# A change to a kernel

A Trainium2 kernel in raw Bass. Each change is traced through the code before it is run; then its result is given, and at the end why.

## The kernel

This version passes the check below. Parts that the changes do not touch are left out, as marked.

~~~python
from contextlib import ExitStack
import concourse.bass as bass
from concourse import mybir
F32 = mybir.dt.float32
F32R = mybir.dt.float32r
ALU = mybir.AluOpType
ACT = mybir.ActivationFunctionType
AX_X = mybir.AxisListType.X
P = 128
BATCH, SEQ, DM = 4, 256, 512
TOK = BATCH * SEQ
MT = TOK // P
# ... lines 13 to 24 left out
NHEAD, HP, NG, NS = 128, 64, 8, 128
DI1 = NHEAD * HP
PAIRS = DI1 // P // NG
# ... lines 28 to 31 left out
C_ID, C_MASK, C_BLK, C_INV, C_ONE = 0, 128, 256, 320, 321
C_N = 322
class Chain:
    def __init__(self, eng, sem, base=0):
        self.eng, self.sem, self.base, self.n = eng, sem, base, 0
# ... lines 37 to 40 left out
    def wait(self, n=None):
# ... lines 42 to 49 left out
def build(nc, I, out):
    with ExitStack() as top:
        sems = {}
        def sem(name):
            if name not in sems:
                sems[name] = top.enter_context(nc.semaphore(name))
            return sems[name]
        def scope():
            return ExitStack()
        def sb(ctx, name, shape, dt=F32):
            return ctx.enter_context(nc.sbuf_tensor(name, shape, dt))
# ... lines 61 to 73 left out
        def norm_stage(tag, x, o, load_x, xT, rms, keep, quant=False):
            with scope() as c:
# ... lines 76 to 97 left out
                with nc.Block() as block:
# ... lines 99 to 192 left out
                    def _(act):
# ... lines 194 to 196 left out
                        if rms:
                            act.wait_ge(s_var, v0 + rounds + 1)
                            act.activation(sd[:], qs[:, :, 0], ACT.Sqrt, bias=eps[:, 2:3],
                                           scale=1.0 / DM).then_inc(s_sd, 1)
# ... lines 201 to 203 left out
                        for m in range(MT):
# ... lines 205 to 207 left out
                            if rms:
                                for k in range(KD):
                                    i = act.activation(hi[:, k, :], src[:, k, :], ACT.Copy, scale=nw[:, k:k + 1])
                            else:
                                i = act.activation(hi, src, ACT.Copy)
# ... lines 213 to 301 left out
def scan_in_proj(nc, sem, sb, banks, I, xT, xc, sz):
    with ExitStack() as c:
# ... lines 304 to 310 left out
        s_tab, s_w = sem("ip_tab"), [sem("ip_w0"), sem("ip_w1")]
# ... lines 312 to 314 left out
        with nc.Block() as block:
            @block.sync
            def _(sp):
                sp.dma_start(cw[:], I["conv_w0"]).then_inc(s_tab, 16)
                sp.dma_start(cb[:], I["conv_b0"]).then_inc(s_tab, 16)
                with sp.Fori(0, CD // 2) as i:
                    for q in range(2):
                        sp.wait_ge(s_lo, i * 2 + (q + 1))
                        sp.dma_start(ws[q][:], rows3(I["w_in0"][bass.ds(i * 2 + q, 1)])).then_inc(s_w[q], 16)
            @block.gpsimd
            def _(pool):
                pool.sem_inc(s_lo, 2)
                with pool.Fori(0, CD // 2) as i:
                    for q in range(2):
                        pool.wait_ge(s_w[q], i * 16 + 16)
# ... lines 330 to 380 left out
def scan_params(nc, sem, sb, banks, I, xc, dt, cst, eps, bc_dram):
    with ExitStack() as c:
        R = RNK + 2 * NST
# ... lines 384 to 399 left out
        with nc.Block() as block:
# ... lines 401 to 444 left out
            def _(act):
# ... lines 446 to 450 left out
                for h in range(NH):
                    t = slice(h * HALF, (h + 1) * HALF)
                    act.wait_ge(s_ss, h + 1)
                    act.activation(sd[:, t], pq[h][0:R, :], ACT.Sqrt, bias=eps[0:R, 1:2],
                                   scale=cst[0:R, C_INV:C_INV + 1]).then_inc(s_sd, 1)
# ... lines 456 to 463 left out
                for k in range(CD):
                    act.activation(dt[:, k, :], dt[:, k, :], ACT.Exp, scale=-1.0).then_inc(s_act, 1)
# ... lines 466 to 468 left out
def selective_scan(nc, sem, sb, banks, I, xc, dt, ident, bc_dram):
    RA = 4
    with ExitStack() as c:
# ... lines 472 to 505 left out
        with nc.Block() as block:
# ... lines 507 to 521 left out
            def _(act):
# ... lines 523 to 525 left out
                act.activation(na[:], al[:], ACT.Copy, scale=-1.0).then_inc(s_a, 1)
                act.wait_ge(s_a, 2)
                act.wait_ge(s_z, RA)
                for half in range(NH):
                    t = slice(half * HALF, (half + 1) * HALF)
                    def decay(k, n):
# ... lines 532 to 534 left out
                        act.activation(da[n % RA][:].rearrange("p (b t) -> p b t", t=SEQ)[:, :, 1:],
                                       src[:, :, 1:], ACT.Exp,
                                       scale=na[:, bass.ds(k, 1), n:n + 1].rearrange("p a n -> p (a n)")
                                       ).then_inc(s_da, 1)
                    def copied(k):
# ... lines 540 to 542 left out
                        act.activation(us[:], u[:], ACT.Copy).then_inc(s_us, 1)
                    def diag(k):
                        act.activation(dg[:], ident, ACT.Copy, scale=dd[:, bass.ds(k, 1)]).then_inc(s_dg, 1)
                    def body(k, last):
# ... lines 547 to 554 left out
                        act.activation(xc[:, bass.ds(k, 1), t], yb[:].unsqueeze(1), ACT.Copy).then_inc(s_fin, 1)
# ... lines 556 to 640 left out
def scan_out_proj(nc, sem, sb, banks, I, xc, sz, o):
    with ExitStack() as c:
# ... lines 643 to 648 left out
        s_w, s_o, s_c, s_y, s_hi, s_lo, s_wh, s_wl = (sem("op_w_in"), sem("op_mm"), sem("op_copied"), sem("op_y"),
                                                      sem("op_hi"), sem("op_lo"), sem("op_w_hi"), sem("op_w_lo"))
        with nc.Block() as block:
            @block.sync
            def _(sp):
                for k in range(CD):
                    sp.dma_start(wo[:, k, :], I["w_out0"][:, k, :]).then_inc(s_w, 16)
            @block.gpsimd
            def _(pool):
                pool.wait_ge(s_w, 16 * CD)
# ... lines 659 to 674 left out
            def _(act):
                for k in range(CD):
                    if k == 0:
                        act.wait_ge(s_w, 16 * CD)
                    act.activation(wh[:, k, :], wo[:, k, :], ACT.Copy).then_inc(s_wh, 1)
                    act.wait_ge(s_y, k + 1)
                    act.activation(yh[k][:], xc[:, k, :], ACT.Copy).then_inc(s_hi, 1)
                for m in range(MT):
                    act.wait_ge(s_o, CD + m)
                    act.activation(o[:, m, :], ob[m][:], ACT.Copy).then_inc(s_c, 1)
# ... lines 685 to 699 left out
def experts(nc, sem, sb, banks, I, xT, o, ident):
    with ExitStack() as c:
# ... lines 702 to 718 left out
        s_w, s_b, s_hi, s_lo = sem("ex_w_in"), sem("ex_b_in"), sem("ex_hi"), sem("ex_lo")
# ... lines 720 to 724 left out
        with nc.Block() as block:
            @block.sync
            def _(sp):
                sp.dma_start(ws[:], I["w_ex"]).then_inc(s_w, 16)
# ... lines 729 to 734 left out
            def _(act):
                act.wait_ge(s_w, 16)
                for k in range(KD):
                    act.activation(wh[:, k, :], ws[:, k, :], ACT.Copy).then_inc(s_hi, 1)
# ... lines 739 to 742 left out
                for m in range(MT):
                    act.wait_ge(s_t, m + 1)
                    act.activation(hT[:, m * P:(m + 1) * P], pb[m % 4][:, 0:P], ACT.Copy).then_inc(s_hT, 1)
# ... lines 746 to 819 left out
def mixer_steps(nc, sem, sb, banks, I, xT, cst, eps, acs_dram, dtT):
    ident = cst[:, C_ID:C_ID + P]
    with ExitStack() as c:
# ... lines 823 to 842 left out
        with nc.Block() as block:
# ... lines 844 to 856 left out
                pool.wait_ge(s_go, 1)
                pool.memset(go[:].rearrange("p (b t) -> p b t", t=SEQ)[:, :, 0:1], 0.0).then_inc(s_go, 1)
            @block.tensor
            def _(pe):
                pe.wait_ge(s_lo, 1)
                for h in range(NH):
                    t = slice(h * HALF, (h + 1) * HALF)
                    for k in range(KD):
                        i = mm3(pe, pd[h][:], (wh[:, k, :], wl[:, k, :]), (xT[0][:, k, t], xT[1][:, k, t]),
                                k == 0, k == KD - 1)
                    i.then_inc(s_p, 1)
                pe.wait_ge(s_dt, 1)
                for m in range(MT):
                    i = pe.transpose(pt[m // 4][:, (m % 4) * P:(m % 4 + 1) * P], dt[:, m * P:(m + 1) * P], ident)
                    if m % 4 == 3:
                        i.then_inc(s_t, 1)
            @block.scalar
            def _(act):
                act.wait_ge(s_in, 48)
                act.activation(wh[:], ws[:], ACT.Copy).then_inc(s_hi, 1)
                for h in range(NH):
                    t = slice(h * HALF, (h + 1) * HALF)
                    act.wait_ge(s_p, h + 1)
                    act.activation(ab[:, t], pd[h][:], ACT.Abs, bias=db[:, 0:1]).then_inc(s_act, 1)
                    act.activation(rl[:, t], pd[h][:], ACT.Relu, bias=db[:, 0:1]).then_inc(s_act, 1)
                act.wait_ge(s_act, 4)
                act.activation(ab[:], ab[:], ACT.Exp, scale=-1.0).then_inc(s_act, 1)
                act.activation(al[:], al[:], ACT.Exp).then_inc(s_act, 1)
                act.wait_ge(s_act, 6)
                act.activation(na[:], al[:], ACT.Copy, scale=-1.0).then_inc(s_act, 1)
                act.activation(ab[:], ab[:], ACT.Ln, bias=eps[:, 3:4]).then_inc(s_act, 1)
            @block.vector
            def _(dve):
                dve.wait_ge(s_in, 48)
                dve.wait_ge(s_hi, 1)
                dve.tensor_tensor(wl[:], ws[:], wh[:].bitcast(F32), ALU.subtract).then_inc(s_lo, 1)
                dve.wait_ge(s_act, 8)
                dve.tensor_tensor(dt[:], ab[:], rl[:], ALU.add).then_inc(s_dt, 1)
                dve.wait_ge(s_dt, 1)
                ch = Chain(dve, s_ch)
                ch.link(dve.tensor_scalar(da[:], dt[:], na[:, 0:1], None, ALU.mult))
                dve.wait_ge(s_go, 2)
                dve.tensor_tensor_scan(acs[:], go[:], da[:], 0.0, ALU.mult, ALU.add).then_inc(s_acs, 1)
                dve.wait_ge(s_acs, 1)
                dve.tensor_copy(ah[:], acs[:]).then_inc(s_rows, 1)
                dve.wait_ge(s_rows, 1)
                dve.tensor_tensor(alo[:], acs[:], ah[:].bitcast(F32), ALU.subtract).then_inc(s_rows, 1)
                for h in range(2):
                    dve.wait_ge(s_t, 1 + h)
                    ch.link(dve.tensor_copy(dtT[:, 4 * h:4 * h + 4, :], pt[h][:].rearrange("p (m t) -> p m t", t=P)))
def mixer_groups(nc, sem, sb, banks, I, xT, acc, cst, eps, acs_dram, dtT):
    ident = cst[:, C_ID:C_ID + P]
    BLK = 3 * P
    NPAIR = NG * PAIRS
    PS = PAIRS + 1
    NSTEP = NG * PS
    RING = PAIRS + 3
    U = 2 * BATCH
    CONVS = 4 + 2 * PAIRS
    def is_bc(s):
        return s % PS == 0
    def pair_of(s):
        return s // PS * PAIRS + s % PS - 1
    def step_of(p):
        return p // PAIRS * PS + p % PAIRS + 1
    def conv_n(s, j):
        return s // PS * CONVS + (j if is_bc(s) else 4 + 2 * (s % PS - 1) + j)
    def turned_pair(s):
        return pair_of(s - 1) if s and not is_bc(s - 1) else None
    def out_tiles(s):
        g, r = divmod(s, PS)
        return [(g - 1, 2 * (r - 1)), (g - 1, 2 * (r - 1) + 1)] if g and s < NSTEP and 1 <= r <= 4 else []
    def new_out_weights(s):
        g, r = divmod(s, PS)
        return [g * PAIRS + 2 * (r - 5) + i for i in range(2)] if s < NSTEP and r >= 5 else []
    def ring_runs(g):
        first = g * PAIRS % RING
        n = min(PAIRS, RING - first)
        return [(0, n, first)] + ([(n, PAIRS, 0)] if n < PAIRS else [])
    with ExitStack() as c:
# ... lines 937 to 943 stand in the diff
        yh0 = sb(c, "mg_yh", [P, PAIRS, P], F32R)
        yl0 = sb(c, "mg_yl", [P, PAIRS, P], F32R)
        cbt = sb(c, "mg_cb", [P, BATCH, BLK])
        hT = [sb(c, f"mg_hT{i}", [P, TOK]) for i in range(2)]
        sg = [sb(c, f"mg_sg{i}", [P, TOK]) for i in range(2)]
        hc = sb(c, "mg_hc", [P, MT, P])
        sq = sb(c, "mg_sq", [P, HALF])
        ssq = sb(c, "mg_ssq", [P, TOK])
        mm = [sb(c, f"mg_m{i}", [P, BLK]) for i in range(4)]
        idr = sb(c, "mg_idr", [P, P], F32R)
        mask = sb(c, "mg_mask", [P, P], F32R)
        lr = sb(c, "mg_lr", [P, 2, HALF], F32R)
        cw = sb(c, "mg_cw", [P, NPAIR + 2 * NG, TAPS])
        cbias = sb(c, "mg_cbias", [P, NPAIR + 2 * NG])
        dp = sb(c, "mg_dp", [P, NPAIR])
        gn = sb(c, "mg_gn", [P, NPAIR])
        sd = sb(c, "mg_sd", [P, MT])
        rs = sb(c, "mg_rs", [P, MT])
        pb = banks(c, "mg_pb", 3)
        gb = banks(c, "mg_gb", 2)
        tb, = banks(c, "mg_tb", 1)
        py = banks(c, "mg_py", 2)
        cb_bank = (gb[0], py[0], py[1], gb[1])
        def as_y(w):
            return w[:].rearrange("p k n -> p (k n)").rearrange("p (q t) -> p q t", t=P)
        yh = [yh0[:], as_y(wh[0])]
        yl = [yl0[:], as_y(wl[0])]
        def y_buf(g, m):
            return m % 2 if g == NG - 1 else 0
        s_tab, s_const = sem("mg_tab"), sem("mg_const")
        s_w, s_wo, s_row = sem("mg_w"), sem("mg_wo"), [sem("mg_row0"), sem("mg_row1")]
        s_hi, s_lo, s_proj = sem("mg_hi"), sem("mg_lo"), sem("mg_proj")
        s_tap, s_ch, s_cv, s_silu, s_gt = (sem("mg_tap"), sem("mg_dve"), sem("mg_conv"), sem("mg_silu"),
                                           sem("mg_gate"))
        s_t, s_hc, s_seg, s_e, s_m = (sem("mg_turned"), sem("mg_hc_ready"), sem("mg_seg"), sem("mg_exp"),
                                      sem("mg_m_ready"))
        s_y, s_y1, s_y2, s_sqt, s_sq = (sem("mg_y_mm"), sem("mg_y1"), sem("mg_y2"), sem("mg_sq_tmp"),
                                        sem("mg_sq_sum"))
        s_cb, s_cbe, s_ss, s_sd, s_rs = (sem("mg_cb_mm"), sem("mg_cb_copied"), sem("mg_ss"), sem("mg_sd"),
                                         sem("mg_rs"))
        s_yh, s_yl, s_wog, s_wgl, s_out, s_acc = (sem("mg_yh"), sem("mg_yl"), sem("mg_wog_ready"),
                                                  sem("mg_wogl_ready"), sem("mg_out"), sem("mg_acc"))
        def conv_dst(s, j):
            return (hT if j < 2 else sg)[s % 2]
        def conv_row(s, j):
            return pair_of(s) if not is_bc(s) else NPAIR + s // PS + (NG if j >= 2 else 0)
        def wait_dst_free(eng, s, h):
            if s >= 2:
                if is_bc(s - 2):
                    eng.wait_ge(s_cb, 4 * ((s - 2) // PS) + 4)
                else:
                    eng.wait_ge(s_y2, 2 * pair_of(s - 2) + h + 1)
        with nc.Block() as block:
            @block.sync
            def _(sp):
                for t, n in ((cw, "cw1"), (cbias, "cb1"), (dp, "d_1"), (gn, "gn_1")):
                    sp.dma_start(t[:], I[n]).then_inc(s_tab, 16)
                def load_w(s):
                    if s:
                        sp.wait_ge(s_lo, s)
                    sp.dma_start(ws[:], I["w_in1"][s]).then_inc(s_w, 16)
                def load_rows(p, h):
                    if p:
                        sp.wait_ge(s_seg, (p - 1) * U + 4 * h + 4)
                    for hh in range(2):
                        r0 = 64 * h + 32 * hh
                        src = acs_dram[:, 2 * p + hh, h * HALF:(h + 1) * HALF]
                        sp.dma_start(lr[r0:r0 + 2, 0, :].bitcast(F32), src).then_inc(s_row[h], 16)
                        sp.dma_start(lr[r0 + 2:r0 + 4, 1, :].bitcast(F32), src).then_inc(s_row[h], 16)
                load_w(0)
                load_w(1)
                sp.wait_ge(s_const, 2)
                load_rows(0, 0)
                load_rows(0, 1)
                for s in range(NSTEP + 1):
                    if s + 2 < NSTEP:
                        load_w(s + 2)
                    p = turned_pair(s)
# ... lines 1022 to 1035 stand in the diff
                    pool.wait_ge(s_w, 16 * s + 16)
                    if s >= 2:
                        pool.wait_ge(s_proj, 4 * (s - 1))
                    pool.tensor_scalar(wh[s % 2][:], ws[:], 1.0, 0.0, ALU.mult, ALU.add).then_inc(s_hi, 1)
                    pool.wait_ge(s_hi, s + 1)
                    pool.tensor_tensor(wl[s % 2][:], ws[:], wh[s % 2][:].bitcast(F32), ALU.subtract
                                       ).then_inc(s_lo, 1)
                def gated(p, h):
                    t = slice(h * HALF, (h + 1) * HALF)
                    s = step_of(p)
                    pool.wait_ge(s_y1, 2 * p + h + 1)
                    pool.wait_ge(s_gt, 2 * p + h + 1)
                    if p >= RING:
                        pool.wait_ge(s_yl, MT * ((p - RING) // PAIRS + 1))
                    pool.tensor_tensor(yb[:, p % RING, t], hT[s % 2][:, t], sg[s % 2][:, t], ALU.mult
                                       ).then_inc(s_y2, 1)
                def squares(p, h):
                    t = slice(h * HALF, (h + 1) * HALF)
                    yv = yb[:, p % RING, t]
                    g, q = divmod(p, PAIRS)
                    pool.wait_ge(s_y2, 2 * p + h + 1)
                    if q == 0:
                        if g:
                            pool.wait_ge(s_ss, g)
                        pool.tensor_tensor(ssq[:, t], yv, yv, ALU.mult).then_inc(s_sq, 1)
                        return
                    n = 2 * (p - g) - 2 + h
                    pool.wait_ge(s_sq, 2 * p + h)
                    pool.tensor_tensor(sq[:], yv, yv, ALU.mult).then_inc(s_sqt, 1)
                    pool.wait_ge(s_sqt, n + 1)
                    pool.tensor_tensor(ssq[:, t], ssq[:, t], sq[:], ALU.add).then_inc(s_sq, 1)
                split(0)
                for s in range(NSTEP + 2):
                    last = turned_pair(s - 1) if s else None
                    if last is not None and (s % PS == 1 or s > NSTEP):
                        gated(last, 1)
                        squares(last, 1)
                    if s + 1 < NSTEP:
                        split(s + 1)
                    if last is not None and not (s % PS == 1 or s > NSTEP):
                        gated(last, 1)
                        squares(last, 1)
                    p = turned_pair(s) if s <= NSTEP else None
                    if p is not None:
                        gated(p, 0)
                        squares(p, 0)
            @block.tensor
            def _(pe):
                n_out, n_hc = [0], [0]
                def proj(s, j, part):
                    if s >= NSTEP:
                        return
                    if part == 0:
                        if j == 0:
                            pe.wait_ge(s_lo, s + 1)
                        t = 4 * s + j - len(pb)
                        if t >= 0:
                            s1, j1 = divmod(t, 4)
                            if is_bc(s1) or j1 < 2:
                                pe.wait_ge(s_cv, conv_n(s1, j1) + 1)
                            else:
                                pe.wait_ge(s_gt, 2 * pair_of(s1) + j1 - 1)
                    n0, t0 = P * (j // 2), HALF * (j % 2)
                    out = pb[(4 * s + j) % len(pb)]
                    for k in (2 * part, 2 * part + 1):
                        i = mm3(pe, out[:], (wh[s % 2][:, k, n0:n0 + P], wl[s % 2][:, k, n0:n0 + P]),
                                (xT[0][:, k, t0:t0 + HALF], xT[1][:, k, t0:t0 + HALF]), k == 0, k == KD - 1)
                    if part:
                        i.then_inc(s_proj, 1)
                def turn(p, h):
                    s = step_of(p)
                    pe.wait_ge(s_silu, conv_n(s, h) + 1)
                    if n_hc[0]:
                        pe.wait_ge(s_hc, n_hc[0])
                    if n_out[0]:
                        pe.wait_ge(s_acc, n_out[0])
                    for m in range(4):
                        mt = 4 * h + m
                        i = pe.transpose(tb[:, m * P:(m + 1) * P], hT[s % 2][:, mt * P:(mt + 1) * P], ident)
                    i.then_inc(s_t, 1)
                    n_hc[0] = 2 * p + h + 1
                def diff(p, b):
                    g, q = divmod(p, PAIRS)
                    h, o = b // 2, (b % 2) * SEQ
                    if b % 2 == 0:
                        pe.wait_ge(s_row[h], 64 * (p + 1))
# ... lines 1122 to 1140 left out
                def y_mm(p, b):
                    g, q = divmod(p, PAIRS)
# ... lines 1143 to 1159 left out
                def shared_kernels(g):
                    s = g * PS
                    pe.wait_ge(s_silu, conv_n(s, 3) + 1)
                    if g:
                        pe.wait_ge(s_m, g * PAIRS * U)
                        pe.wait_ge(s_y1, 2 * g * PAIRS)
# ... lines 1166 to 1173 left out
                def square_sums(g):
                    pe.wait_ge(s_sq, 2 * (g + 1) * PAIRS)
                    pe.wait_ge(s_m, (g + 1) * PAIRS * U)
# ... lines 1177 to 1180 left out
                def out_tile(g, m):
                    n = g * MT + m
                    pe.wait_ge(s_yl, n + 1)
                    if m == 0:
                        pe.wait_ge(s_wgl, (g + 1) * PAIRS)
# ... lines 1186 to 1189 left out
                    for k in range(PAIRS):
                        last = mm3(pe, tb[:], (yh[i][:, k, :], yl[i][:, k, :]), (wogh[:, k, :], wogl[:, k, :]),
                                   k == 0, k == PAIRS - 1)
# ... lines 1193 to 1195 left out
                for s in range(NSTEP + 1):
                    p, outs = turned_pair(s), out_tiles(s)
                    if p is not None:
# ... lines 1199 to 1208 left out
                        if outs:
                            out_tile(*outs[0])
# ... lines 1211 to 1216 left out
                        if outs:
                            out_tile(*outs[1])
# ... lines 1219 to 1223 left out
                    proj(s, 1, 0)
                    proj(s, 1, 1)
                    if outs:
                        square_sums(s // PS - 1)
                    if not is_bc(s):
                        shared_kernels(s // PS)
                    if outs:
                        out_tile(*outs[0])
                    proj(s, 2, 0)
                    proj(s, 2, 1)
                    proj(s, 3, 0)
                    if outs:
                        out_tile(*outs[1])
                    proj(s, 3, 1)
                square_sums(NG - 1)
                for m in range(MT):
                    out_tile(NG - 1, m)
            @block.vector
            def _(dve):
                dve.memset(lr[:, 0, :].bitcast(F32), -1.0).then_inc(s_const, 1)
                dve.memset(lr[:, 1, :].bitcast(F32), 1.0).then_inc(s_const, 1)
                dve.tensor_copy(idr[:], ident).then_inc(s_const, 1)
                dve.tensor_copy(mask[:], cst[:, C_MASK:C_MASK + P]).then_inc(s_const, 1)
                dve.wait_ge(s_tab, 64)
                def tap(k, s, j):
                    if s >= NSTEP:
                        return
                    n = conv_n(s, j)
                    if k == 1:
                        dve.wait_ge(s_tap, n + 1)
                    else:
                        dve.wait_ge(s_ch, 2 * n + k - 1)
                    dst, w = conv_dst(s, j), cw[:, conv_row(s, j), :]
                    d3 = dst[:, (j % 2) * HALF:(j % 2 + 1) * HALF].rearrange("p (b t) -> p b t", t=SEQ)[:, :, k:]
                    s3 = pb[(4 * s + j) % len(pb)][:].rearrange("p (b t) -> p b t", t=SEQ)[:, :, :SEQ - k]
                    i = dve.scalar_tensor_tensor(out=d3, in0=s3, scalar=w[:, TAPS - 1 - k:TAPS - k], in1=d3,
                                                 op0=ALU.mult, op1=ALU.add)
                    i.then_inc(s_ch if k < TAPS - 1 else s_cv, 1)
                def taps(s, j):
                    for k in range(1, TAPS):
                        tap(k, s, j)
                def times_step(p, h):
                    dve.wait_ge(s_t, 2 * p + h + 1)
                    if p:
                        dve.wait_ge(s_y, (p - 1) * U + 4 * h + 4)
                    dst = hc[:, 4 * h:4 * h + 4, :].rearrange("p m (a c) -> p m a c", c=HP)
                    src = tb[:].rearrange("p (m a c) -> p m a c", a=2, c=HP)
                    dtv = dtT[:, 4 * h:4 * h + 4, 2 * p:2 * p + 2].unsqueeze(3).to_broadcast([P, 4, 2, HP])
                    dve.tensor_tensor(dst, src, dtv, ALU.mult).then_inc(s_hc, 1)
                def kernel_of(p, u):
                    n = p * U + u
                    dve.wait_ge(s_e, n + 1)
                    if n >= 4:
                        dve.wait_ge(s_y, n - 3)
                    if u == 0 and p % PAIRS == 0:
                        dve.wait_ge(s_cbe, BATCH * (p // PAIRS + 1))
                    dve.tensor_tensor(mm[u % 4][:], gb[u % 2][:, 0:BLK], cbt[:, u // 2, :], ALU.mult
                                      ).then_inc(s_m, 1)
                def skip(p, h):
                    t = slice(h * HALF, (h + 1) * HALF)
                    s = step_of(p)
                    dve.wait_ge(s_y, p * U + 4 * h + 4)
                    dve.scalar_tensor_tensor(out=hT[s % 2][:, t], in0=hT[s % 2][:, t], scalar=dp[:, p:p + 1],
                                             in1=py[h][:], op0=ALU.mult, op1=ALU.add).then_inc(s_y1, 1)
                def shared_out(g):
                    for b in range(BATCH):
                        dve.wait_ge(s_cb, g * BATCH + b + 1)
                        dve.tensor_copy(cbt[:, b, :], cb_bank[b][:, 0:BLK]).then_inc(s_cbe, 1)
                def low(g, m):
                    n, i = g * MT + m, y_buf(g, m)
                    dve.wait_ge(s_yh, n + 1)
                    for q0, q1, r0 in ring_runs(g):
                        ins = dve.tensor_tensor(yl[i][:, q0:q1, :], yb[:, r0:r0 + q1 - q0, m * P:(m + 1) * P],
                                                yh[i][:, q0:q1, :].bitcast(F32), ALU.subtract)
                    ins.then_inc(s_yl, 1)
                def add(g, m):
                    dve.wait_ge(s_out, g * MT + m + 1)
                    if m == 0:
                        dve.wait_ge(s_rs, g + 1)
                    dve.scalar_tensor_tensor(out=acc[:, m, :], in0=tb[:], scalar=rs[:, m:m + 1],
# ... lines 1304 to 1310 stand in the diff
                    dve.wait_ge(s_sd, g + 1)
                    dve.reciprocal(rs[:], sd[:]).then_inc(s_rs, 1)
                for s in range(NSTEP + 1):
                    p, outs, ow = turned_pair(s), out_tiles(s), new_out_weights(s)
                    bc = is_bc(s)
                    if p is not None:
# ... lines 1317 to 1348 stand in the diff
                            taps(s, 3)
                        continue
                    if bc:
                        for j in range(4):
                            taps(s, j)
                        continue
                    if outs:
                        low(*outs[0])
                    taps(s, 0)
                    if outs:
                        scales(outs[0][0])
                    taps(s, 1)
                    shared_out(s // PS)
                    if outs:
                        add(*outs[0])
                        low(*outs[1])
                        add(*outs[1])
                scales(NG - 1)
                low(NG - 1, 0)
                low(NG - 1, 1)
                for m in range(MT):
                    add(NG - 1, m)
                    if m + 2 < MT:
                        low(NG - 1, m + 2)
                dve.wait_ge(s_acc, NG * MT)
            @block.scalar
            def _(act):
                act.wait_ge(s_tab, 64)
                def first_tap(s, j):
                    if s >= NSTEP:
                        return
                    act.wait_ge(s_proj, 4 * s + j + 1)
                    wait_dst_free(act, s, j % 2)
                    dst, w = conv_dst(s, j), conv_row(s, j)
                    act.activation(dst[:, (j % 2) * HALF:(j % 2 + 1) * HALF], pb[(4 * s + j) % len(pb)][:],
                                   ACT.Identity, bias=cbias[:, w:w + 1], scale=cw[:, w, TAPS - 1:TAPS]
                                   ).then_inc(s_tap, 1)
                def silu(s, j):
                    if s >= NSTEP:
                        return
                    act.wait_ge(s_cv, conv_n(s, j) + 1)
                    t = slice((j % 2) * HALF, (j % 2 + 1) * HALF)
                    dst = conv_dst(s, j)
                    act.activation(dst[:, t], dst[:, t], ACT.Silu).then_inc(s_silu, 1)
                def gate(s, h):
                    if s >= NSTEP:
                        return
                    act.wait_ge(s_proj, 4 * s + h + 3)
                    wait_dst_free(act, s, h)
                    act.activation(sg[s % 2][:, h * HALF:(h + 1) * HALF], pb[(4 * s + 2 + h) % len(pb)][:], ACT.Silu
                                   ).then_inc(s_gt, 1)
                def decay(p, u):
                    act.wait_ge(s_seg, p * U + u + 1)
                    act.activation(gb[u % 2][:, 0:BLK], gb[u % 2][:, 0:BLK], ACT.Exp).then_inc(s_e, 1)
                def high(g, m):
                    n, i = g * MT + m, y_buf(g, m)
                    act.wait_ge(s_y2, 2 * (g + 1) * PAIRS - (1 if m < 4 else 0))
                    back = 2 if g == NG - 1 and m >= 2 else 1
                    if n >= back:
                        act.wait_ge(s_out, n - back + 1)
                    if i:
                        act.wait_ge(s_proj, 4 * NSTEP)
                    for q0, q1, r0 in ring_runs(g):
                        ins = act.activation(yh[i][:, q0:q1, :], yb[:, r0:r0 + q1 - q0, m * P:(m + 1) * P], ACT.Copy)
                    ins.then_inc(s_yh, 1)
                def high_weight(w):
# ... lines 1415 to 1421 stand in the diff
                                   ).then_inc(s_sd, 1)
                for s in range(NSTEP + 1):
                    p, outs, ow = turned_pair(s), out_tiles(s), new_out_weights(s)
                    bc = is_bc(s)
                    if p is not None:
                        decay(p, 0)
# ... lines 1428 to 1449 stand in the diff
                                silu(s, j)
                            continue
                        silu(s, 0)
                        silu(s, 1)
                        gate(s, 0)
                        gate(s, 1)
                        continue
                    if bc:
                        for j in range(4):
                            first_tap(s, j)
                        for j in range(4):
                            silu(s, j)
                        continue
                    if outs:
                        high(*outs[0])
                    first_tap(s, 0)
                    if outs:
                        root(outs[0][0])
                    first_tap(s, 1)
                    if outs:
                        high(*outs[1])
                    silu(s, 0)
                    silu(s, 1)
                    gate(s, 0)
                    gate(s, 1)
                root(NG - 1)
                for m in range(MT):
                    high(NG - 1, m)
def ffn(nc, sem, sb, banks, I, xT, o, ident):
    with ExitStack() as c:
        CW = 2 * QB
        ws = sb(c, "ff_ws", [P, 2, KD, CW])
        w2s = sb(c, "ff_w2s", [P, 2, DM])
        wh = [sb(c, f"ff_wh{i}", [P, 2, KD, CW], F32R) for i in range(2)]
        wl = [sb(c, f"ff_wl{i}", [P, 2, KD, CW], F32R) for i in range(2)]
        w2h = [sb(c, f"ff_w2h{i}", [P, 2, DM], F32R) for i in range(2)]
        w2l = [sb(c, f"ff_w2l{i}", [P, 2, DM], F32R) for i in range(2)]
        sc = sb(c, "ff_sc", [P, 2, FC, KD, 2])
        sc2 = sb(c, "ff_sc2", [P, FC, 2, KD])
        g = [sb(c, f"ff_g{i}", [P, CW]) for i in range(2)]
        h = [sb(c, f"ff_h{i}", [P, CW]) for i in range(2)]
        qa = [sb(c, f"ff_qa{i}", [P, 2]) for i in range(2)]
        qs = [sb(c, f"ff_qs{i}", [P, 2]) for i in range(2)]
        qr = [sb(c, f"ff_qr{i}", [P, 2]) for i in range(2)]
        hh = [sb(c, f"ff_hh{i}", [P, CW], F32R) for i in range(2)]
        hl = [sb(c, f"ff_hl{i}", [P, CW], F32R) for i in range(2)]
        pg = banks(c, "ff_pg", 3)
        pt = banks(c, "ff_pt", 2)
        po = banks(c, "ff_po", 2)
        s_sc, s_w, s_dq, s_hi, s_lo = sem("ff_sc_in"), sem("ff_w_in"), sem("ff_dequant"), sem("ff_hi"), sem("ff_lo")
        s_gu, s_g, s_h0, s_h, s_ch = sem("ff_gu"), sem("ff_silu"), sem("ff_h0"), sem("ff_h_ready"), sem("ff_dve")
        s_gate = sem("pool_gate")
        s_t, s_hh, s_hl, s_o, s_acc, s_z = (sem("ff_turned"), sem("ff_hh_ready"), sem("ff_hl_ready"), sem("ff_out"),
                                            sem("ff_acc"), sem("ff_zeroed"))
        LINKS = 4
        def chunks(eng, body):
            with eng.Fori(0, FC // 2) as i:
                for par in range(2):
                    body(i * 2 + par, par)
            body(FC - 1, 0)
        with nc.Block() as block:
            @block.sync
            def _(sp):
                sp.dma_start(sc[:], I["w13_scale"].partition_broadcast(P).rearrange(
                    "p a (s f k b) -> p (a s) f k b", s=2, f=FC, k=KD)).then_inc(s_sc, 16)
                sp.dma_start(sc2[:], I["w2_scale"].partition_broadcast(P).rearrange(
                    "p a (f b n) -> p (a f) b n", f=FC, b=2)).then_inc(s_sc, 16)
                def body(f, par):
                    sp.wait_ge(s_lo, f * 2 + 2)
                    sp.dma_start(ws[:], I["w13"][bass.ds(f, 1)].rearrange("a p s k n -> (a p) s k n")
                                 ).then_inc(s_w, 16)
                    sp.dma_start(w2s[:], I["w2"][bass.ds(f, 1)].rearrange("a p b n -> (a p) b n")).then_inc(s_w, 16)
                chunks(sp, body)
            @block.gpsimd
            def _(pool):
                pool.sem_inc(s_lo, 2)
                def body(f, par):
                    pool.wait_ge(s_dq, f * 3 + 3)
                    pool.wait_ge(s_o, f * MT + 1)
                    fl = lambda a: a[:].rearrange("p a k n -> p (a k n)")
# ... lines 1530 to 1576 left out
            def _(act):
                def body(f, par):
                    base = f * MT
                    def hi(m):
                        act.wait_ge(s_t, base + (m + 1))
                        act.wait_ge(s_o, base + (m + MT))
                        act.activation(hh[m % 2][:], pt[m % 2][:, 0:CW], ACT.Copy).then_inc(s_hh, 1)
# ... lines 1584 to 1592 left out
            def _(dve):
# ... lines 1594 to 1599 left out
                def dequantise(f, part):
                    dve.wait_ge(s_w, f * 32 + 32)
# ... lines 1602 to 1648 left out
def laid_out(a):
# ... lines 1650 to 1670 left out
    gate, hid = w1[:DI1].reshape(NG, PAIRS, P, DM), w1[DI1:2 * DI1].reshape(NG, PAIRS, P, DM)
# ... lines 1672 to 1675 left out
    for g in range(NG):
        steps.append(np.concatenate([B[g], C[g]]))
        steps += [np.concatenate([hid[g, q], gate[g, q]]) for q in range(PAIRS)]
# ... lines 1679 to 1683 left out
    return {
# ... lines 1685 to 1707 left out
        "d_1": col(np.repeat(f("L1_attn_Dp"), HP), NG * PAIRS),
        "gn_1": col(f("L1_attn_gnorm_w"), NG * PAIRS),
        "w_out1": f("L1_attn_out_proj_w").T.reshape(NG * PAIRS, P, DM),
# ... lines 1711 to 1729 left out
~~~

## The check

Each version is built for the chip and then run in the instruction-level simulator with its race detector on. The run must end, and the outputs must be finite and agree with the reference within bounds. A version can fail by a data race, a semaphore race, a deadlock, NaN or inf, wrong values, a read of memory that it has not written, or a refusal by the build. The simulator fills memory that was never written with NaN and refuses most reads of bytes that still belong to an earlier tile.

## Change 1, to the kernel above

~~~diff
--- before.py
+++ after.py
@@ -937,7 +937,7 @@
         ws = sb(c, "mg_ws", [P, KD, 2 * P])
         wh = [sb(c, f"mg_wh{i}", [P, KD, 2 * P], F32R) for i in range(2)]
         wl = [sb(c, f"mg_wl{i}", [P, KD, 2 * P], F32R) for i in range(2)]
-        wos = sb(c, "mg_wos", [P, DM])
+        wos = [sb(c, f"mg_wos{i}", [P, DM]) for i in range(2)]
         wogh = sb(c, "mg_wogh", [P, PAIRS, DM], F32R)
         wogl = sb(c, "mg_wogl", [P, PAIRS, DM], F32R)
         yb = sb(c, "mg_y", [P, RING, TOK])
@@ -1022,14 +1022,14 @@
                     more = p is not None and p + 1 < NPAIR
                     if more:
                         load_rows(p + 1, 0)
-                    for w in new_out_weights(s) if s < NSTEP else []:
-                        if w:
-                            sp.wait_ge(s_wgl, w)
-                        sp.dma_start(wos[:], I["w_out1"][w]).then_inc(s_wo, 16)
                     if s == NSTEP:
                         break
                     if more:
                         load_rows(p + 1, 1)
+                    for w in new_out_weights(s + 1):
+                        if w >= 2:
+                            sp.wait_ge(s_wgl, w - 1)
+                        sp.dma_start(wos[w % 2][:], I["w_out1"][w]).then_inc(s_wo, 16)
             @block.gpsimd
             def _(pool):
                 def split(s):
@@ -1304,7 +1304,7 @@
                                              in1=acc[:, m, :], op0=ALU.mult, op1=ALU.add).then_inc(s_acc, 1)
                 def low_weight(w):
                     dve.wait_ge(s_wog, w + 1)
-                    dve.scalar_tensor_tensor(out=wogl[:, w % PAIRS, :], in0=wos[:], scalar=gn[:, w:w + 1],
+                    dve.scalar_tensor_tensor(out=wogl[:, w % PAIRS, :], in0=wos[w % 2][:], scalar=gn[:, w:w + 1],
                                              in1=wogh[:, w % PAIRS, :].bitcast(F32), op0=ALU.mult,
                                              op1=ALU.subtract).then_inc(s_wgl, 1)
                 def scales(g):
@@ -1317,32 +1317,32 @@
                         times_step(p, 0)
                         kernel_of(p, 0)
                         kernel_of(p, 1)
+                        times_step(p, 1)
                         if outs:
                             low(*outs[0])
-                        times_step(p, 1)
+                        if ow:
+                            low_weight(ow[0])
                         tap(1, s, 0)
                         kernel_of(p, 2)
                         tap(2, s, 0)
                         kernel_of(p, 3)
                         tap(3, s, 0)
-                        if ow:
-                            low_weight(ow[0])
                         tap(1, s, 1)
                         kernel_of(p, 4)
                         tap(2, s, 1)
                         kernel_of(p, 5)
                         tap(3, s, 1)
+                        if ow:
+                            low_weight(ow[1])
                         if outs:
                             add(*outs[0])
+                            low(*outs[1])
                         skip(p, 0)
                         if bc:
                             taps(s, 2)
                         kernel_of(p, 6)
                         kernel_of(p, 7)
-                        if ow:
-                            low_weight(ow[1])
                         if outs:
-                            low(*outs[1])
                             add(*outs[1])
                         skip(p, 1)
                         if bc:
@@ -1415,7 +1415,7 @@
                     act.wait_ge(s_wo, 16 * w + 16)
                     if w >= PAIRS:
                         act.wait_ge(s_out, w // PAIRS * MT)
-                    act.activation(wogh[:, w % PAIRS, :], wos[:], ACT.Copy, scale=gn[:, w:w + 1]).then_inc(s_wog, 1)
+                    act.activation(wogh[:, w % PAIRS, :], wos[w % 2][:], ACT.Copy, scale=gn[:, w:w + 1]).then_inc(s_wog, 1)
                 def root(g):
                     act.wait_ge(s_ss, g + 1)
                     act.activation(sd[:], gb[1][:, BLK:BLK + MT], ACT.Sqrt, bias=eps[:, 2:3], scale=1.0 / GRP
@@ -1428,22 +1428,22 @@
                         decay(p, 1)
                         if outs:
                             high(*outs[0])
+                        if ow:
+                            high_weight(ow[0])
                         first_tap(s, 0)
                         decay(p, 2)
                         decay(p, 3)
-                        if ow:
-                            high_weight(ow[0])
                         first_tap(s, 1)
                         decay(p, 4)
                         decay(p, 5)
+                        if ow:
+                            high_weight(ow[1])
                         if bc:
                             first_tap(s, 2)
+                        if outs:
+                            high(*outs[1])
                         decay(p, 6)
                         decay(p, 7)
-                        if ow:
-                            high_weight(ow[1])
-                        if outs:
-                            high(*outs[1])
                         if bc and s < NSTEP:
                             first_tap(s, 3)
                             for j in range(4):
~~~

### Trace

1. Hunks in order.
 - Allocation: `wos` goes from one [P, DM] tile to two, `mg_wos0` and `mg_wos1`, 2048 more bytes per partition.
 - SP: the `w_out1` loads move one step earlier (`new_out_weights(s + 1)`), go after `load_rows(p + 1, 1)`, write `wos[w % 2]`, and wait for `s_wgl >= w - 1` only when `w >= 2`. They still increment `s_wo`.
 - DVE `low_weight`: reads `wos[w % 2]`.
 - DVE step: `times_step(p, 1)` goes before `low(*outs[0])`; both `low_weight` calls and `low(*outs[1])` go earlier.
 - ACT `high_weight`: reads `wos[w % 2]`.
 - ACT step: both `high_weight` calls and `high(*outs[1])` go earlier.

2. Constants: DI1 = 8192, PAIRS = 8, PS = 9, NSTEP = 72, NPAIR = 64, RING = 11, U = 8, MT = 8. `new_out_weights(5)` = [0, 1], (6) = [2, 3], (8) = [6, 7], (14) = [8, 9], (71) = [62, 63]. The shifted loop issues 0, 1 at SP trip 4, 2, 3 at trip 5, and 62, 63 at trip 70. Trip 71 asks for step 72, which gives []. Every weight is loaded once, in order, before the break at trip 72.

3. Space. Bytes per partition in `mixer_groups`: ws 4096, wh 8192, wl 8192, wos 4096, wogh and wogl 32768, yb 45056, yh0 and yl0 8192, cbt 6144, hT and sg 16384, hc 4096, sq and ssq 6144, mm 6144, idr and mask 1024, lr 4096, cw 1280 (with TAPS = 4), cbias 320, dp and gn 512, sd and rs 64. Total 156800. The arguments add xT 32768, acc 16384, dtT 4096 if it is [P, 8, 128], cst 1288, eps about 16: 211352. The Trainium skill's SBUF page gives about 208 KiB usable, about 212,800 bytes. That leaves about 1,500 bytes. The shapes of the outer tensors are left out, so this is tight but not shown to overflow.

4. Is a `wos` slot overwritten while still read? Load 2 writes `wos[0]` after `sp.wait_ge(s_wgl, 1)`, which `low_weight(0)` meets. `low_weight(0)` itself waited for `s_wog >= 1`, so the ACT read finished too. Load 3 waits for 2 and load 63 for 62. `low_weight` calls run in order of w on DVE. The write-after-read side is closed by `if w >= 2: sp.wait_ge(s_wgl, w - 1)`.

5. Is the read of a slot after its load ordered? The producer is `sp.dma_start(wos[w % 2][:], I["w_out1"][w]).then_inc(s_wo, 16)`. The consumer is `act.wait_ge(s_wo, 16 * w + 16)`.
 At trip 4, w = 0 has no wait and w = 1 has no wait. Both DMAs go out back to back, into different tiles but onto one semaphore. ACT's first wait is `s_wo >= 16`.
 Before the change, load 1 had to pass `s_wgl >= 1`, and that needs `low_weight(0)`, which needs `high_weight(0)`, which had already passed `s_wo >= 16`. Only one load was ever in flight, so the threshold had a single meaning.
 Now increments of load 0 and of load 1 can both contribute to the first 16. The Trainium skill's DMA page states that a transfer's engines finish independently, that completion is not FIFO per issuing engine, and that two DMAs in flight on one semaphore let a wait pass before the earlier one has landed; it asks for one semaphore per in-flight slot.

6. Could another wait hold load 1 back until load 0 has landed? Between the two `dma_start` lines stands only `if w >= 2`, false for w = 1. Nothing on SP waits for `s_wo`. The SP queue's issue order gives no completion order. The first pair is therefore unordered on every schedule.

7. A middle pair: at trip 5, load 2 waits for `s_wgl >= 1` and load 3 for `s_wgl >= 2`. `low_weight(1)` needs only `s_wog >= 2`, which follows `s_wo >= 32`; it says nothing about load 2. Loads 2 and 3 can overlap, and `high_weight(2)` waits for 48 out of a possible 64. The same holds for 62 and 63. The fault repeats and is not limited to the start.
 Contrast the other slots: `scan_in_proj` uses `s_w[q]`, one per slot; `load_rows` raises `s_row[h]` by 64 in a batch and PE waits for the whole batch, `64 * (p + 1)`. Neither asks for an intermediate value with two loads open.

8. Does the earlier `high_weight(ow[0])` deadlock? At s = 5 ACT needs load 0, issued at SP trip 4. That trip needs `load_w(6)` (`s_lo >= 6`, from pool's `split(5)`) and the row loads, gated by diffs of the pair in step 4. None needs ACT's step 5. For w = 8, `act.wait_ge(s_out, 8)` needs all eight tiles of group 0, which run at steps 10 to 13; w = 8 is used at step 14. No cycle.
 SP trip 5 blocks for load 3 on `low_weight(1)` in step 5, which needs `high_weight(1)` after `decay(p, 5)`; those row loads were issued before. `load_w(8)` comes later but only `split(8)` needs it. No cycle.

9. Does `times_step(p, 1)` before `low(*outs[0])` block? It waits for `s_t >= 2p + 2`. `out_tile` and `turn` share `tb`, and `turn` waits for `s_acc`. DVE had `times_step(p, 1)` ahead of `add(*outs[0])` before the change as well, so `turn(p, 1)` cannot depend on that tile's `add`. Whether it sits after `out_tile` lies in lines left out, but its wait on `n_out[0]` after such an `out_tile` would have needed that later add. It must come first on PE, hence it does not need this `low`.

10. `high(*outs[1])` before `decay(p, 6)`: at s = 11, tiles 2 and 3 of group 0. Tile 3 waits for `s_out >= 3`, that is tile 2's matmuls. DVE's `add(*outs[0])` preceded `kernel_of(p, 6)` already, so tile 2 needs no kernel past 5, and decays 0 to 5 are done on ACT. `low(*outs[1])` then writes `yl[0]` after `s_yh`, which follows that `s_out`; the overwrite is ordered after PE's reads. `add(*outs[0])` stands before it. Closed.

11. Operand legality: the new tiles have the old shape, dtype and memory, and the ACT and DVE forms are unchanged. `wogh` and `wogl` are still rewritten only after `s_out`, and PE's m = 0 tile still waits for `s_wgl >= (g + 1) * PAIRS`.

12. Weighing. Slots, reordering and index shift hold. The `s_wo` wait does not: at w = 0 two open DMAs can both meet `s_wo >= 16`, on every schedule, so the race detector should object there. The same fact could be reported as a data race on `wos[0]`, but its form is a wait that different increments can meet. The space margin of about 1,500 bytes is a lesser risk. A pass would require the simulator to treat loads of one queue as completing in order. The forecast is a semaphore race.

Verdict before the run: it fails with a semaphore race (chance of passing: 17 in 100).

### Result

The version failed with a semaphore race.

~~~text
SemaphoreRace: Activation (I-20421) waits for semaphore $193 mg_wo >= 16, which can be met by SP (I-3849) (incremented it to 16) and also by SP (I-3850) (incremented it to 32): on hardware the wait may pass after either.
~~~

## Trying a fix

Step 5 found this fault, and step 7 found its recurrences. The message's 16 is ACT's threshold in `high_weight(0)` on `mg_wo`; SP I-3849 and I-3850 are loads 0 and 1, counting to 16 and 32. The wait must cover the whole pair.

~~~diff
--- before.py
+++ after.py
@@ -1413,5 +1413,5 @@
                     ins.then_inc(s_yh, 1)
                 def high_weight(w):
-                    act.wait_ge(s_wo, 16 * w + 16)
+                    act.wait_ge(s_wo, 32 * (w // 2) + 32)
                     if w >= PAIRS:
                         act.wait_ge(s_out, w // PAIRS * MT)
~~~

Each even weight now waits for both loads of its pair, 32 through 1024. Load w + 2 needs `low_weight(w)`, hence comes after that wait, so its increment cannot stand in for either load. No semaphore or tile is added. The new dependence is on the odd load, which needs only `low_weight` from an earlier step, so no cycle appears. A fault in the reordered tile work, hidden so far, is the remaining risk; a pass is likely. Chance of passing: 87 in 100.

The patched version passed the check.

The run confirms that waiting for a whole pair removes the race; the patched version was not run on a chip. The patch cures the fault for every pair and keeps both tiles, the earlier loads and the reordering. It gives up one overlap: ACT can no longer convert an even weight while its odd partner is still in flight. The printed code shows no other place to mend. No reordered hunk was tested alone.

## Why change 1 failed

Two DMAs in flight on one semaphore let a wait for the first one's count pass before that one has landed; the rule comes from the DMA page of the Trainium skill. Before the change, `if w: sp.wait_ge(s_wgl, w)` kept one load open. A chip can be harmed: the skill reports stale partitions measured on trn2, and ACT could read unlanded bytes of `wos[0]`. This kernel on a chip: not run.

The trace in hindsight. Step 5 decided it, with step 6 showing that nothing on SP holds load 1 back. Its call for one semaphore per in-flight slot is one remedy; the pass shows that a wait for the whole pair also serves, as step 7 saw in `load_rows`. The sums in step 3 agree on a recount, though they assumed left-out values and outer shapes; the patched version keeps both tiles and passes, so the build's space doubt is settled. Steps 8 and 9 leaned partly on left-out PE lines, step 9 by inference from the earlier passing order. The patched version keeps that reordering and ran to the end, which settles the deadlock doubts in the simulator. The message does not name step 7's later pairs.

To carry over. When a single staging tile loaded by DMA becomes two and the wait before each load is loosened to match, check that no completion semaphore has two loads open while a consumer waits for the first one's value; give each slot its own semaphore, or wait for the whole batch and hold the next batch's loads behind that wait.
